# Key layout for the score matmuls built by SBUF-to-SBUF DMA, a narrower query/key split tile, and batched loads of expert offsets

A Trainium2 kernel in raw Bass, reviewed for correctness before it was run.

## The reference

~~~python
import numpy as np
import jax
import jax.numpy as jnp
def _softmax(x, axis=-1):
    return jax.nn.softmax(x, axis=axis)
def _gelu(x):
    return jax.nn.gelu(x, approximate=True)
def _silu(x):
    return jax.nn.silu(x)
def _sigmoid(x):
    return jax.nn.sigmoid(x)
def _layernorm(x, axis=-1, eps=1e-05):
    m = jnp.mean(x, axis=axis, keepdims=True)
    v = jnp.var(x, axis=axis, keepdims=True)
    return (x - m) / jnp.sqrt(v + eps)
def _scatter_add(tgt, idx, src, axis=0):
    return tgt.at[idx].add(src)
def _segment_sum(src, seg, n):
    return jax.ops.segment_sum(src, seg, n)
kernel_name = 'mk_sandwich_d1_jaxref_r4_da72ca'
def setup_inputs(seed: int=0):
    np.random.seed(seed)
    _w = jnp.asarray
    def _L0_attn_setup():
        import jax, jax.numpy as jnp
        import numpy as np
        DIM = 256
        DIM_HEAD = 64
        HEADS = DIM // DIM_HEAD
        B, N = (2, 512)
        LN_EPS = 1e-05
        RMS_EPS = 1e-08
        def _rmsnorm(x, gamma):
            d = x.shape[-1]
            norm = jnp.linalg.norm(x, axis=-1, keepdims=True) * d ** (-0.5)
            return x / jnp.maximum(norm, RMS_EPS) * gamma
        def _layernorm(x, gamma, beta):
            mu = jnp.mean(x, axis=-1, keepdims=True)
            var = jnp.var(x, axis=-1, keepdims=True)
            return (x - mu) * jax.lax.rsqrt(var + LN_EPS) * gamma + beta
        key = jax.random.key(seed)
        ks = jax.random.split(key, 8)
        s = DIM ** (-0.5)
        return {'x': jax.random.normal(ks[0], (B, N, DIM), dtype=jnp.float32), 'ln_gamma': jnp.ones((DIM,), jnp.float32), 'ln_beta': jnp.zeros((DIM,), jnp.float32), 'q_gamma': jnp.ones((DIM_HEAD,), jnp.float32), 'k_gamma': jnp.ones((DIM_HEAD,), jnp.float32), 'w_q': jax.random.normal(ks[1], (DIM, DIM), jnp.float32) * s, 'w_k': jax.random.normal(ks[2], (DIM, DIM), jnp.float32) * s, 'w_v': jax.random.normal(ks[3], (DIM, DIM), jnp.float32) * s, 'w_o': jax.random.normal(ks[4], (DIM, DIM), jnp.float32) * s, 'b_o': jnp.zeros((DIM,), jnp.float32)}
    _L0_attn_in = _L0_attn_setup()
    def _L0_ffn_setup():
        import jax, jax.numpy as jnp
        import numpy as np
        B, S, H, E = (2, 2048, 256, 8)
        SCALE = 0.5
        key = jax.random.key(seed)
        k1, k2 = jax.random.split(key)
        x = jax.random.normal(k1, (B, S, H), dtype=jnp.float32)
        gate_w = jax.random.normal(k2, (E, H), dtype=jnp.float32) * 0.02
        coeff = SCALE * (1.0 + 0.05 * jnp.arange(E, dtype=jnp.float32))
        expert_w = coeff[:, None, None] * jnp.eye(H, dtype=jnp.float32)
        return {'x': x, 'gate_w': gate_w, 'expert_w': expert_w}
    _L0_ffn_in = _L0_ffn_setup()
    _d = {'L0_attn_x': _L0_attn_in['x'], 'L0_attn_ln_gamma': _L0_attn_in['ln_gamma'], 'L0_attn_ln_beta': _L0_attn_in['ln_beta'], 'L0_attn_q_gamma': _L0_attn_in['q_gamma'], 'L0_attn_k_gamma': _L0_attn_in['k_gamma'], 'L0_attn_w_q': _L0_attn_in['w_q'], 'L0_attn_w_k': _L0_attn_in['w_k'], 'L0_attn_w_v': _L0_attn_in['w_v'], 'L0_attn_w_o': _L0_attn_in['w_o'], 'L0_attn_b_o': _L0_attn_in['b_o'], 'L0_ffn_gate_w': _L0_ffn_in['gate_w'], 'L0_ffn_expert_w': _L0_ffn_in['expert_w']}
    _x0 = _d['L0_attn_x']
    _d['L0_attn_x'] = jax.random.normal(jax.random.fold_in(jax.random.key(seed), 1), (2, 2048, 256), dtype=_x0.dtype)
    del _x0
    return _d
def reference(L0_attn_x, L0_attn_ln_gamma, L0_attn_ln_beta, L0_attn_q_gamma, L0_attn_k_gamma, L0_attn_w_q, L0_attn_w_k, L0_attn_w_v, L0_attn_w_o, L0_attn_b_o, L0_ffn_gate_w, L0_ffn_expert_w):
    def _L0_attn_ref(x, ln_gamma, ln_beta, q_gamma, k_gamma, w_q, w_k, w_v, w_o, b_o):
        import jax, jax.numpy as jnp
        import numpy as np
        DIM = 256
        DIM_HEAD = 64
        HEADS = DIM // DIM_HEAD
        B, N = (2, 512)
        LN_EPS = 1e-05
        RMS_EPS = 1e-08
        def _rmsnorm(x, gamma):
            d = x.shape[-1]
            norm = jnp.linalg.norm(x, axis=-1, keepdims=True) * d ** (-0.5)
            return x / jnp.maximum(norm, RMS_EPS) * gamma
        def _layernorm(x, gamma, beta):
            mu = jnp.mean(x, axis=-1, keepdims=True)
            var = jnp.var(x, axis=-1, keepdims=True)
            return (x - mu) * jax.lax.rsqrt(var + LN_EPS) * gamma + beta
        h, dh = (HEADS, DIM_HEAD)
        xn = _layernorm(x, ln_gamma, ln_beta)
        def proj(w):
            y = xn @ w.T
            b, n, _ = y.shape
            return y.reshape(b, n, h, dh).transpose(0, 2, 1, 3)
        q = proj(w_q)
        k = proj(w_k)
        v = proj(w_v)
        qn = _rmsnorm(q, q_gamma) * dh ** (-0.5)
        kn = _rmsnorm(k, k_gamma)
        sim = jnp.einsum('bhid,bhjd->bhij', qn, kn)
        attn = jax.nn.softmax(sim, axis=-1)
        out = jnp.einsum('bhij,bhjd->bhid', attn, v)
        b, _, n, _ = out.shape
        out = out.transpose(0, 2, 1, 3).reshape(b, n, h * dh)
        return out @ w_o.T + b_o
    def _L0_ffn_ref(x, gate_w, expert_w):
        import jax, jax.numpy as jnp
        import numpy as np
        B, S, H, E = (2, 2048, 256, 8)
        SCALE = 0.5
        scores = jnp.einsum('bsh,eh->bse', x, gate_w)
        chosen = jnp.argmax(scores, axis=-1)
        onehot = jax.nn.one_hot(chosen, gate_w.shape[0], dtype=x.dtype)
        expert_out = jnp.einsum('bsh,efh->bsef', x, expert_w)
        return x + jnp.einsum('bsef,bse->bsf', expert_out, onehot)
    x = L0_attn_x
    x = x + _layernorm(_L0_attn_ref(_layernorm(x, axis=-1), L0_attn_ln_gamma, L0_attn_ln_beta, L0_attn_q_gamma, L0_attn_k_gamma, L0_attn_w_q, L0_attn_w_k, L0_attn_w_v, L0_attn_w_o, L0_attn_b_o), axis=-1)
    x = x + _layernorm(_L0_ffn_ref(_layernorm(x, axis=-1), L0_ffn_gate_w, L0_ffn_expert_w), axis=-1)
    return x
_drawn_inputs = setup_inputs
def setup_inputs(seed=0):
    import zlib
    import numpy as np
    out = dict(_drawn_inputs(seed))
    spreads = {'L0_attn_ln_gamma': (1.0, 0.2),
     'L0_attn_ln_beta': (0.0, 0.1),
     'L0_attn_q_gamma': (1.0, 0.2),
     'L0_attn_k_gamma': (1.0, 0.2),
     'L0_attn_b_o': (0.0, 0.1)}
    factors = {}
    for name, (base, spread) in spreads.items():
        noise = np.random.default_rng([zlib.crc32(name.encode()), seed]).standard_normal(out[name].shape)
        drawn = base * np.exp(spread * noise) if base else spread * noise
        out[name] = jnp.asarray(drawn.astype(out[name].dtype))
    for name, factor in factors.items():
        out[name] = (out[name] * factor).astype(out[name].dtype)
    return out
~~~

## The kernel before

This version passed the check below.

Parts that the change does not touch are left out, as marked.

~~~python
import math
from contextlib import ExitStack
import concourse.bass as bass
from concourse import mybir
def build(nc, x, wqkvT, woT, weT, wgT, ln_gamma, ln_beta, q_gamma, k_gamma, b_o, out):
    f32, f32r, u32 = mybir.dt.float32, mybir.dt.float32r, mybir.dt.uint32
    f16, bf16 = mybir.dt.float16, mybir.dt.bfloat16
    ALU, ACT, AX = mybir.AluOpType, mybir.ActivationFunctionType, mybir.AxisListType
    P = 128
    NB, N, D = x.shape
    DH = q_gamma.shape[0]
    H = D // DH
    KH = D // P
    NE = wgT.shape[1]
    NT = N // P
    TG = 4
    NG = NT // TG
    QB = 1024
    NQB = N // QB
    QT = QB // P
    BANK = 512
    STEPS = NQB * NT
    LAG = 6
    OUT = 2
    NEF, NHI, NLO = 6, 6, 4
    VW = DH + 1 + DH
    VS = VW + 1
    LN_OPS = 2 * TG + 1
    LN_EPS, RMS_EPS = 1e-5, 1e-8
    KSCALE = 32.0
    QMAX = 512.0
    TOP = 10.5
    NTOK = NB * N
    RW = D + 3
    NPG = NTOK // P + NE - 1
    NSL = 2 * -(-NPG // 2)
    NPR = NSL // 2
    PASSES = [(0, 0, 4), (1, 0, 2), (1, 2, 3), (1, 3, 4)]
    GATE, PAGE = 5, 18
    MAGIC = 2.0 ** 23
    TIDS = NE + 9
    NOT, NU = 6, 4
    DG = D + NE
    NP = NT // 2
    with ExitStack() as ctx:
        def sb(name, shape, dt):
            return ctx.enter_context(nc.sbuf_tensor(name, shape, dt))
        def sem(name):
            return ctx.enter_context(nc.semaphore(name))
        x_all = sb("x_all", [P, NT, D], f32)
        wqkv_h, wqkv_l = (sb(n, [P, KH, 3 * D + NE], f32r) for n in ("wqkv_h", "wqkv_l"))
        wo_h, wo_l = (sb(n, [P, KH, DG], f32r) for n in ("wo_h", "wo_l"))
# ... lines 53 to 64 left out
        XT = NT - (NEF - 4) * QB // D
        whole = [e_f[:, i, :] for i in range(4)]
        whole += [x_all[:, XT + i * TG:XT + (i + 1) * TG, :].rearrange("p t d -> p (t d)") for i in range(NEF - 4)]
        high = [e_h[:, i, :] for i in range(4)] + [e_x[:, i, :] for i in range(2)]
        low = [e_l[:, i, :] for i in range(NLO)]
        wo_T = e_f32[:, 2048:2048 + KH * D].rearrange("p (k n) -> p k n", k=KH)
        bo_T = e_f32[:, 2048 + KH * D:2048 + KH * D + KH]
        sq = [e_f32[:, (2 + i) * 2 * D:(3 + i) * 2 * D] for i in range(2)]
        e_l16 = e_l[:, :, :].rearrange("p s n -> p (s n)")
        qk_n = [e_l16[:, i * 4 * D:(i + 1) * 4 * D].bitcast(f32) for i in range(2)]
        e_h16 = e_h[:, :, :].rearrange("p s n -> p (s n)")
        xhat = e_h16[:, 0:2 * TG * D].bitcast(f32).rearrange("p (t d) -> p t d", d=D)
        qk_s = [a[:, 2048:2048 + 6 * H * DH].rearrange("p (h c) -> p h c", h=2 * H)
                for a in (e_h16, e_l16)]
        q_sq = e_h16[:, 3584:3584 + 2 * D].bitcast(f32)
        k32 = k_T[:, :, :].rearrange("p a n -> p (a n)").bitcast(f32)
        attn = attn_x1[:, 0:NT * D].rearrange("p (t h d) -> p t h d", t=NT, h=H)
        heads_out = attn_x1[:, 0:NT * D].rearrange("p (t d) -> p t d", t=NT)
        x1_all = attn_x1[:, :].rearrange("p (t d) -> p t d", d=RW)
        q32 = q_T[:, :].bitcast(f32)
        e_l32 = e_l16.bitcast(f32)
        IN_K = 2 * H * N // 2 // (2 * RW)
# ... lines 87 to 129 left out
        dump = [e_f32[:, i * D:(i + 1) * D] for i in range(4)]
        def scratch(at, shape, rows=P):
            n = math.prod(shape)
            a = e_f2[0:rows, at:at + n]
            return a.rearrange("p (a b) -> p a b", b=shape[1]) if len(shape) == 2 else a
        MT = TG * max(gb - ga for _, ga, gb in PASSES)
# ... lines 136 to 138 left out
        TABLE = 4 * MT * NE + 5 * NE + MT
# ... lines 140 to 157 left out
        banks = ctx.enter_context(nc.psum_tensor("banks", [P, 8 * BANK], f32))
        def bank(i, n=1):
            return banks[:, i * BANK:(i + n) * BANK]
        ps_S = [bank(2 * i, 2) for i in range(3)]
        ps_O = bank(6, 2).rearrange("p (b c) -> p b c", c=BANK)[:, :, 0:QT // 2 * (DH + 1)].rearrange(
            "p b (q c) -> p b q c", c=DH + 1)
        ps_T = bank(0, 2).rearrange("p (k c) -> p k c", k=KH)
        ps_QK = [bank(2), bank(3)]
        ps_V = [bank(4)[:, 0:D], bank(5)[:, 0:D]]
        ps_VG = [bank(4)[:, 0:DG], bank(5)[:, 0:DG]]
        ps_TQ = bank(6).bitcast(f16)[:, 0:H * P]
        ps_TK = bank(7).bitcast(f16)[:, 0:2 * H * P]
        ps_Y = [[bank(2 + i % 2 * 2 + t)[:, 0:DG] for t in range(2)] for i in range(NP)]
        ps_R = bank(6)[:, D:D + (MT + 1) * NE].rearrange("p (t e) -> p t e", e=NE)
        ps_TX = [bank(i).rearrange("p (k t c) -> p k t c", k=KH, t=2) for i in range(2)]
        ps_U = [bank(2 + i).rearrange("p (t c) -> p t c", t=2) for i in range(NU)]
        ps_T3 = [bank(i).rearrange("p (k t c) -> p k t c", k=KH, t=2) for i in range(2)]
        ps_WT = bank(6).rearrange("p (k n) -> p k n", k=KH)
        ps_BT = bank(7)[:, 0:KH]
        ps_WG = bank(7)[:, 16:16 + KH * NE].rearrange("p (k e) -> p k e", k=KH)
        ps_BG = bank(7)[0:3, 64:64 + NE]
# ... lines 179 to 183 left out
        WSLOTS = NT // 2 // KH
# ... lines 185 to 189 left out
        CQ, CESC, CV, CIV = (c_[:, i:i + 1] for i in range(4))
        tmp = [c_[:, i:i + 1] for i in range(4, 16)]
        def sems(names):
            return [sem("s_" + n) for n in names.split()]
        s_x, s_small, s_wq, s_wo, s_we, s_init, s_sc = (sem("s_" + n) for n in "x small wq wo we init sc".split())
        s_rt = [sem(f"s_rt{i}") for i in range(NPR)]
        s_o = [sem(f"s_o{i}") for i in range(NOT)]
        s_wx = [sem(f"s_wx{i}") for i in range(NE // 2)]
        s_cast = [sem(f"s_cast{i}") for i in range(NHI)]
        s_id, s_ones, s_wf, s_qg, s_q2 = sems("id ones wf qg q2")
        s_xr, s_xw, s_tid, s_wI, s_wl2 = sems("xr xw tid wI wl2")
        s_prep, s_const, s_ws, s_woc, s_wgc, s_bc, s_wm, s_b2, s_bq, s_wl = sems("prep const ws woc wgc bc wm b2 bq wl")
        s_dve, s_dq, s_eps, s_xh, s_ys, s_ss, s_qkn, s_lo, s_vl, s_qe, s_qs, s_mxD, s_nb = sems("dve dq eps xh ys ss qkn lo vl qe qs mxD nb")
        s_El, s_Oev, s_root = sems("El Oev root")
        s_rl, s_al, s_k1, s_x1, s_b1, s_k2, s_base, s_gs, s_hot, s_pg, s_tab = sems("rl al k1 x1 b1 k2 base gs hot pg tab")
        s_hl, s_uk, s_fin = sems("hl uk fin")
        s_prepA, s_wh, s_bh, s_wt, s_sd, s_yh, s_sq, s_vh, s_nr, s_hi, s_ke, s_mx = sems("prepA wh bh wt sd yh sq vh nr hi ke mx")
        s_E, s_EhA, s_ah, s_y2, s_r1, s_r2, s_xn, s_weh = sems("E EhA ah y2 r1 r2 xn weh")
        s_hh, s_us, s_ur, s_warm, s_baseA = sems("hh us ur warm baseA")
# ... lines 209 to 212 left out
        rows_d = nc.dram_tensor("rows_d", (NSL * P, RW), f32).ap()
        def spread(ap, axis, n):
# ... lines 215 to 217 left out
            return ap.to_broadcast(shape)
        def tiles(q):
            return min(2, NPG - 2 * q)
        def act_bases(q):
            return q % 2 == 0 and tiles(q) == 2
        def bases(q, by_act):
            return sum(act_bases(i) if by_act else tiles(i) - act_bases(i) for i in range(q + 1))
        def swapped(at):
            return at * P // BANK % 2
        def groups(body):
            for gi in range(NG):
                body(gi, first=gi == 0, last=gi == NG - 1)
        ALL = H * STEPS
        END = 3
        def act_casts(s):
            return s % ALL >= ALL - END or s % 8 == 7
        def dma_casts(s):
            return not act_casts(s)
        def expert_at(s):
# ... lines 237 to 246 left out
        def _(sp):
            sp.dma_start(x_all[:, 0:TG, :], x_d[:, 0:TG, :]).then_inc(s_x, 16)
            sp.dma_start(raw_wqkv, wqkvT.rearrange("(k p) n -> p k n", p=P)).then_inc(s_wq, 16)
            sp.dma_start(raw_wg[:, :, :], wgT.rearrange("(k p) n -> p k n", p=P)).then_inc(s_small, 16)
            for dst, src in ((qg_row, q_gamma), (kg_row, k_gamma)):
                sp.dma_start(dst[:, :], src.partition_broadcast(P)).then_inc(s_small, 16)
            sp.dma_start(bo_row[:, :], b_o.partition_broadcast(3)).then_inc(s_small, 16)
            sp.dma_start(raw_wo, woT.rearrange("(k p) n -> p k n", p=P)).then_inc(s_wo, 16)
            for gi in range(1, NG):
                sp.wait_ge(s_x, gi * 16)
                sp.dma_start(x_all[:, gi * TG:(gi + 1) * TG, :], x_d[:, gi * TG:(gi + 1) * TG, :]).then_inc(s_x, 16)
            sp.wait_ge(s_tid, TIDS)
            sp.dma_start(rows_d.rearrange("(s p) w -> p s w", p=P).bitcast(u32), spread(absent[:, :], 1, NSL)).then_inc(s_init, 16)
            weT_k = weT.rearrange("(k p) (e d) -> p k e d", p=P, d=D)
            sp.wait_ge(s_xh, KH * WSLOTS)
            for k in range(KH):
                sp.dma_start(raw_we[:, k], weT_k[:, k, 0:WSLOTS]).then_inc(s_we, 16)
            for e in range(WSLOTS, NE):
                sp.wait_ge(s_wl2, KH * (e - WSLOTS + 1))
                sp.dma_start(raw_we[:, :, e - WSLOTS, :], weT_k[:, :, e]).then_inc(s_wx[e - WSLOTS], 16)
            for e in range(WSLOTS, NE):
                sp.wait_ge(s_wl2, KH * (e + 1))
                for k in range(KH):
                    at = k * WSLOTS + e - WSLOTS
                    sp.dma_start(x_all[:, at, :], x_d[:, at, :]).then_inc(s_xw, 16)
            for b in range(0, NB):
                for i in range(NEF - 4):
                    at = XT + i * TG
                    sp.wait_ge(s_El, max(s for s in range((b + 1) * ALL) if s % ALL % NEF == 4 + i) + 1)
                    sp.dma_start(x_all[:, at:at + TG, :], x_d[:, b * NT + at:b * NT + at + TG, :]).then_inc(s_xr, 16)
                for gi in range(NG if b + 1 < NB else 0):
                    g = (b + 1) * NG + gi
                    sp.wait_ge(s_xn, (g - NG + 1) * TG)
                    sp.wait_ge(s_xr, (b + 1) * (NEF - 4) * 16)
                    sp.wait_ge(s_x, g * 16)
                    sp.dma_start(x_all[:, gi * TG:(gi + 1) * TG, :], x_d[:, g * TG:(g + 1) * TG, :]).then_inc(s_x, 16)
            sp.wait_ge(s_sc, NB * NT * 16)
            for q in range(NPR):
                sp.dma_start(rt[q], rows_d[q * 2 * P:(q + 1) * 2 * P, :].rearrange("(t p) w -> p t w", p=P)).then_inc(s_rt[q], 16)
            for i in range(NOT):
                sp.wait_ge(s_o[i], sum(tiles(q) for q in range(i, NPR, NOT)) * 16)
        @block.gpsimd
        def _(pool):
# ... lines 290 to 295 left out
            for i in range(2 * H):
                pool.memset(rcol[:, i:i + 1], 1.0 if i < H else 1.0 / KSCALE).then_inc(s_ones, 1)
            pool.memset(v_mm[:, :, DH:DH + 1], 1.0).then_inc(s_ones, 1)
            pool.wait_ge(s_id, 2)
# ... lines 300 to 309 left out
            pool.tensor_scalar(lower[:, :], line_no[:, :], -1.0, None, ALU.max).then_inc(s_id, 1)
            pool.tensor_scalar(third[:, :], line_no[:, :], 1.0, 0.0, ALU.add, ALU.min).then_inc(s_id, 1)
            pool.wait_ge(s_wh, KH + 1)
            pool.tensor_tensor(wqkv_l[:, :, 3 * D:], raw_wg[:, :, :], wqkv_h[:, :, 3 * D:].bitcast(f32), ALU.subtract).then_inc(s_wf, 1)
# ... lines 314 to 391 left out
        def _(act):
# ... lines 393 to 397 left out
            def prepare():
# ... lines 399 to 406 left out
                act.wait_ge(s_wgc, 1)
                act.activation(wqkv_h[:, :, 3 * D:], raw_wg[:, :, :], ACT.Copy).then_inc(s_wh, 1)
                act.activation(ones3[:, :], ones[:, :], ACT.Copy).then_inc(s_bh, 1)
            def prepare_bias():
                act.wait_ge(s_bq, 1)
                act.activation(bq_hi, ps_BQ, ACT.Copy).then_inc(s_bh, 1)
                act.wait_ge(s_prep, 6)
                act.activation(tmp[7], tmp[6], ACT.Sqrt).then_inc(s_prepA, 1)
            def transposed_output_weights():
                act.wait_ge(s_woc, 3)
                act.activation(wo_h[:, :, 0:D], raw_wo, ACT.Copy).then_inc(s_wh, 1)
                act.wait_ge(s_WT, 1)
                act.activation(wo_T, ps_WT, ACT.Copy).then_inc(s_wt, 1)
                act.activation(bo_T, ps_BT, ACT.Copy).then_inc(s_wt, 1)
            def gate_of_output():
                act.wait_ge(s_WG, 1)
                act.activation(wo_h[:, :, D:], ps_WG, ACT.Copy).then_inc(s_wh, 1)
                act.activation(bo_hi[:, D:], ps_BG, ACT.Copy).then_inc(s_wh, 1)
                act.wait_ge(s_bc, 3)
                act.activation(bo_hi[:, 0:D], boc[:, :], ACT.Copy).then_inc(s_wh, 1)
            for b in range(0, NB):
                def root(g):
# ... lines 429 to 431 left out
                def high_y(g):
# ... lines 433 to 435 left out
                    if g // NG * NP > 0:
                        act.wait_ge(s_Y, g // NG * NP)
                    act.activation(y_both[g % 2][0][:, :, :], ps_T, ACT.Copy).then_inc(s_yh, 1)
                def squares(n, at, t):
                    act.wait_ge(s_P, n + 1)
# ... lines 441 to 443 left out
                    act.activation(v_mm[:, at * H:(at + 1) * H, 0:DH], ps_V[t % 2].rearrange("p (h d) -> p h d", h=H),
                                   ACT.Copy, scale=CV).then_inc(s_vh, 1)
                    act.activation(x_gate[:, at, :], ps_VG[t % 2][:, D:], ACT.Copy,
                                   scale=sd[:, n // TG % 2, t:t + 1]).then_inc(s_vh, 1)
# ... lines 448 to 451 left out
                                   bias=wmean[:, w:w + 1]).then_inc(s_weh, 1)
                def norms(n):
                    act.wait_ge(s_ss, n + 1)
                    act.activation(nr[:, :], ss[:, :], ACT.Sqrt, scale=1.0 / DH).then_inc(s_nr, 1)
                def high_qk(n, t):
                    qn, qs = qk_n[t % 2], qk_s[t % 2]
                    act.wait_ge(s_qg, n + 1)
                    if n - 1 > 0:
                        act.wait_ge(s_T2, n - 1)
                    for first, at in ((0, 2 * DH), (H, 0)) if swapped(n % NT) else ((0, 0), (H, 2 * DH)):
                        act.activation(qs[:, first:, at:at + DH], qn[:, first * DH:].rearrange("p (h d) -> p h d", d=DH), ACT.Copy).then_inc(s_hi, 1)
                def move_q(n, at):
                    if n == 0:
                        act.wait_ge(s_wf, 2)
                    act.wait_ge(s_T2, n + 1)
                    act.activation(q_T[:, :].rearrange("p (h n) -> p h n", h=H)[:, :, at * P:(at + 1) * P],
                                   ps_TQ.rearrange("p (h n) -> p h n", h=H), ACT.Copy).then_inc(s_qe, 1)
                def move_k(n, at):
                    act.wait_ge(s_T2, n + 1)
                    act.activation(k_T[:, :, :].rearrange("p a (h n) -> p h a n", h=H)[:, :, :, at * P:(at + 1) * P],
                                   ps_TK.rearrange("p (h a n) -> p h a n", h=H, a=2), ACT.Copy).then_inc(s_ke, 1)
                def root_of_largest():
                    act.wait_ge(s_mxB, b * NQB + 1)
                    act.activation(top[:, :], ps_mB[0], ACT.Sqrt).then_inc(s_mx, 1)
                def a_act(gi, first=False, last=False):
                    g = b * NG + gi
                    for t in range(TG):
                        n, at = g * TG + t, gi * TG + t
                        squares(n, at, t)
                        if not (first and t < 1):
# ... lines 482 to 504 left out
                def exp_step(hh, h, k):
                    s = hh * STEPS + k
                    if s == b * ALL + 1:
                        act.wait_ge(s_ss, end)
                    if s == b * ALL or s == b * ALL + NT:
                        act.wait_ge(s_nb, 2 * (b * NQB + k // NT) + 2)
# ... lines 511 to 516 left out
                def round_step(j):
                    act.wait_ge(s_PV, j - NHI + 1)
                    act.wait_ge(s_E, j + 1)
                    act.activation(high[j % ALL % NHI], whole[j % ALL % NEF], ACT.Copy).then_inc(s_EhA, 1)
                def bias_of(h, qb):
                    return nbias[:, qb, h:h + 1]
                def head_act(b, h):
# ... lines 524 to 630 left out
        def _(dve):
# ... lines 632 to 708 left out
            for b in range(0, NB):
                def group_stats(g, gi):
                    dve.wait_ge(s_x, g * 16 + 16)
                    for t in range(TG):
                        dve.bn_stats(st[:, t, :], x_all[:, gi * TG + t, :]).then_inc(s_dve, 1)
                    dve.wait_ge(s_dve, g * LN_OPS + TG)
                    for t in range(TG):
                        dve.bn_aggr(mv[:, t, :], st[:, t, :]).then_inc(s_dve, 1)
                def group_normal(g, gi):
                    dve.wait_ge(s_sd, g + 1)
                    dve.reciprocal(rs[:, :], sd[:, g % 2, :]).then_inc(s_dve, 1)
# ... lines 720 to 737 left out
                def normal_qk(n, t):
                    dve.wait_ge(s_nr, n + 1)
                    dve.scalar_tensor_tensor(out=nm[:, :], in0=nr[:, :], scalar=RMS_EPS, in1=rcol[:, :],
                                             op0=ALU.max, op1=ALU.mult).then_inc(s_dq, 1)
                    dve.wait_ge(s_dq, 2 * n + 1)
                    dve.reciprocal(rn[:, :], nm[:, :]).then_inc(s_dq, 1)
                    dve.wait_ge(s_dq, 2 * n + 2)
                    if n - 1 > 0:
                        dve.wait_ge(s_lo, n - 1)
                    if 2 * n - 2 > 0:
                        dve.wait_ge(s_hi, 2 * n - 2)
                    if n - 1 > 0:
                        dve.wait_ge(s_q2, n - 1)
                    dve.tensor_tensor(qk_n[t % 2].rearrange("p (h d) -> p h d", d=DH),
                                      ps_QK[t % 2].rearrange("p (h d) -> p h d", d=DH),
                                      spread(rn[:, :], 2, DH), ALU.mult).then_inc(s_qkn, 1)
                def low_qk(n, at, t):
                    dve.wait_ge(s_hi, 2 * n + 2)
                    qs = qk_s[t % 2]
                    hi = 2 * DH * swapped(at)
                    dve.tensor_tensor(qs[:, :, DH:2 * DH], qk_n[t % 2].rearrange("p (h d) -> p h d", d=DH),
                                      qs[:, :, hi:hi + DH], ALU.subtract).then_inc(s_lo, 1)
                    dve.wait_ge(s_q2, n + 1)
                    dve.tensor_reduce(qn2[:, at:at + 1, :].rearrange("p o h -> p (o h)"),
                                      q_sq[:, :].rearrange("p (h d) -> p h d", d=DH), AX.X, ALU.add).then_inc(s_qs, 1)
                def expert_mean(w):
                    e, k = w // KH, w % KH
                    dve.wait_ge(s_wI, w + 1)
                    dve.tensor_reduce(wesum[:, w:w + 1], raw_we[:, k, e % WSLOTS, :], AX.X, ALU.add).then_inc(s_wm, 1)
                    dve.wait_ge(s_wm, 2 * w + 1)
                    dve.tensor_scalar(wmean[:, w:w + 1], wesum[:, w:w + 1], -1.0 / D, None, ALU.mult).then_inc(s_wm, 1)
                def low_expert(w):
# ... lines 770 to 772 left out
                    dve.scalar_tensor_tensor(out=we_l[:, k, cols], in0=raw_we[:, k, e % WSLOTS, :], scalar=wmean[:, w:w + 1],
                                             in1=we_h[:, k, cols].bitcast(f32), op0=ALU.add, op1=ALU.subtract).then_inc(s_wl2, 1)
                def a_dve(gi, first=False, last=False):
                    g = b * NG + gi
                    for t in range(TG):
# ... lines 778 to 798 left out
                        if last and t == 2:
                            bias(0)
                def largest(qb):
                    c, half = b * NQB + qb, QT * (qb + 1)
                    dve.wait_ge(s_qs, b * NT + half)
                    dve.tensor_reduce(qmx[:, :], qn2[:, half - QT:half, :].rearrange("p t h -> p h t"), AX.X, ALU.max).then_inc(s_mxD, 1)
                def largest_diagonal(qb):
                    c = b * NQB + qb
                    dve.wait_ge(s_mxT, c + 1)
                    dve.tensor_reduce(qmT[:, :], ps_mT[qb], AX.X, ALU.max).then_inc(s_mxD, 1)
                    dve.wait_ge(s_mxD, 3 * c + 2)
                    dve.tensor_scalar(qmD[:, :], ident[0:H, 0:H], qmT[:, 0:1], None, ALU.mult).then_inc(s_mxD, 1)
                def largest_out(qb):
                    c = b * NQB + qb
                    dve.wait_ge(s_mxB, c + 1)
                    dve.tensor_copy(top[:, :], ps_mB[qb]).then_inc(s_root, 1)
                def root_of_largest(qb):
                    dve.wait_ge(s_root, 9 * b + 1)
                    dve.tensor_scalar(root2[:, :].bitcast(u32), top[:, :].bitcast(u32), 0.5, 532487680.0, ALU.mult, ALU.add).then_inc(s_root, 1)
                    for i in range(2):
# ... lines 819 to 824 left out
                        if i == 0:
                            dve.wait_ge(s_root, 9 * b + 5)
                            dve.tensor_scalar(root2[:, :], root2[:, :], 0.5, None, ALU.mult).then_inc(s_root, 1)
                def bias(qb):
                    c = b * NQB + qb
                    if qb == 0:
# ... lines 831 to 835 left out
                    dve.wait_ge(s_nb, 2 * c + 1)
                    dve.tensor_scalar(nbias[:, qb, :], nbias[:, qb, :], CESC, TOP, ALU.mult, ALU.add).then_inc(s_nb, 1)
                def move_q(n, at):
                    dve.wait_ge(s_T2, n + 1)
                    dve.tensor_copy(q_T[:, :].rearrange("p (h n) -> p h n", h=H)[:, :, at * P:(at + 1) * P],
                                    ps_TQ.rearrange("p (h n) -> p h n", h=H)).then_inc(s_qe, 1)
                if b == 0:
                    group_stats(0, 0)
# ... lines 844 to 853 left out
                low_qk(end - 1, NT - 1, NT - 1)
                move_q(end - 2, NT - 2)
                largest(1)
                move_q(end - 1, NT - 1)
                largest_diagonal(1)
                def parts(hh, h, k):
                    s = hh * STEPS + k
                    if s < b * ALL + 2:
                        dve.wait_ge(s_q2, end - 1 + k)
                        dve.wait_ge(s_hi, 2 * (end - 1 + k))
                    if s == b * ALL + 2:
                        dve.wait_ge(s_T2, end)
                    if s - NLO + 1 > 0:
                        dve.wait_ge(s_PV, s - NLO + 1)
                    if act_casts(s):
                        dve.wait_ge(s_EhA, casts(act_casts, s))
                    else:
                        dve.wait_ge(s_cast[s % ALL % NHI], 16 * slot_casts(s))
                    dve.tensor_tensor(low[s % ALL % NLO], whole[s % ALL % NEF], high[s % ALL % NHI], ALU.subtract).then_inc(s_El, 1)
                def move_out(h, qb):
                    unit = (b * H + h) * NQB + qb
                    dve.wait_ge(s_PV, unit * NT + NT)
# ... lines 876 to 883 left out
                def low_attention(i):
# ... lines 885 to 888 left out
                    dve.tensor_tensor(lo[:, :, at:at + 2 * P].rearrange("p k (t c) -> p k t c", t=2), ps_T3[i % 2],
                                      hi[:, :, at:at + 2 * P].rearrange("p k (t c) -> p k t c", t=2).bitcast(f32), ALU.subtract).then_inc(s_al, 1)
                def head_dve(b, h):
                    hh = b * H + h
# ... lines 893 to 1085 left out
        def _(pe):
# ... lines 1087 to 1097 left out
            def bias_rows():
                pe.wait_ge(s_wq, 16)
                for c0, c1 in ((0, 2 * D), (2 * D, 3 * D)):
                    ins = products(ps_BQ[:, c0:c1], [(spread(bet[:, k], 1, 3), raw_wqkv[:, k, c0:c1]) for k in range(KH)])
                ins.then_inc(s_bq, 1)
            def transposed_output_weights():
                pe.wait_ge(s_b2, 3)
# ... lines 1105 to 1109 left out
                for n in range(KH):
                    ins = pe.matmul(ps_BT[:, n:n + 1], boc[0:1, n * P:(n + 1) * P], ones[0:1, 0:1], start=True, stop=True)
                ins.then_inc(s_WT, 1)
            def gate_of_output():
                pe.wait_ge(s_wt, 2)
                for k in range(KH):
                    products(ps_WG[:, k, :], [(wo_T[:, n, k * P:(k + 1) * P], raw_wg[:, n, :]) for n in range(KH)])
                ins = products(ps_BG, [(spread(bo_T[:, n], 1, 3), raw_wg[:, n, :]) for n in range(KH)])
                ins.then_inc(s_WG, 1)
            def transpose_group(g, done):
                for k in range(KH):
                    for t in range(TG):
                        ins = pe.transpose(ps_T[:, k, t * P:(t + 1) * P], xhat[:, t, k * P:(k + 1) * P], ident[:, :])
                ins.then_inc(done, 1)
            def three(t, w_h, w_l, c0, c1, a_h=y_h, a_l=y_l):
                tok = slice(t * P, (t + 1) * P)
# ... lines 1126 to 1141 left out
            def transpose_qk(n, t):
                qs = qk_s[t % 2]
                pe.wait_ge(s_lo, n + 1)
                if (sum(pb < b for pb, _, _ in PASSES) - 1) * PAGE + 2 > 0:
                    pe.wait_ge(s_pg, (sum(pb < b for pb, _, _ in PASSES) - 1) * PAGE + 2)
                if n > 0:
                    pe.wait_ge(s_qe, n)
                if n > 0:
                    pe.wait_ge(s_ke, n)
                for h in range(H):
                    at = DH * swapped(n % NT)
                    pe.transpose(ps_TQ[:, h * P:(h + 1) * P], qs[:, h, at:at + 2 * DH], ident16[:, :])
                for h in range(H):
                    for a in range(2):
                        ins = pe.transpose(ps_TK[:, (2 * h + a) * P:(2 * h + a + 1) * P],
                                           qs[:, H + h, a * DH:(a + 2) * DH], ident16[:, :])
                ins.then_inc(s_T2, 1)
            for b in range(0, NB):
                def group_T(g):
                    pe.wait_ge(s_xh, g * TG + TG)
                    if g > 0:
                        pe.wait_ge(s_ys, g)
                    transpose_group(g, s_T)
                def a_pe(gi, first=False, last=False):
                    g = b * NG + gi
                    for t in range(TG):
# ... lines 1168 to 1182 left out
                        if not (first and t < 1) and not (last and t == TG - 1):
                            transpose_qk(n - 1, t - 1)
                def largest_T(qb):
                    c = b * NQB + qb
                    pe.wait_ge(s_mxD, 3 * c + 1)
                    pe.transpose(ps_mT[qb], qmx[:, :], ident[:, :]).then_inc(s_mxT, 1)
                def largest_everywhere(qb):
                    c = b * NQB + qb
                    pe.wait_ge(s_mxD, 3 * c + 3)
                    pe.matmul(ps_mB[qb], ones[0:H, :], qmD[:, :], start=True, stop=True).then_inc(s_mxB, 1)
                if b * H * STEPS > 0:
                    pe.wait_ge(s_E, b * H * STEPS)
                if b == 0:
# ... lines 1196 to 1202 left out
                    pe.wait_ge(s_wf, 1)
                pe.wait_ge(s_ys, b * NG + 1)
                if b * NT - 2 > 0:
                    pe.wait_ge(s_gs, b * NT - 2)
# ... lines 1207 to 1213 left out
                end = b * NT + NT
                def scores(hh, h, *ks):
                    for part in ("cross", "high"):
                        for s in [hh * STEPS + k for k in ks]:
                            qb, j = s % STEPS // NT, s % NT
                            cross = part == "cross"
                            if cross:
                                if s - 2 > 0:
                                    pe.wait_ge(s_E, s - 2)
                            for c in range(QB // BANK):
                                rows = slice(0, P) if cross else slice(c * DH, (c + 1) * DH)
                                at = h * N + qb * QB + c * BANK
                                ins = pe.matmul(ps_S[s % ALL % 3][:, c * BANK:(c + 1) * BANK],
                                                k_T[rows, 1 - c if cross else c, h * N + j * P:h * N + (j + 1) * P],
                                                q_T[rows, at:at + BANK], start=cross, stop=not cross, skip_group_check=True)
                            if not cross:
                                ins.then_inc(s_S, 1)
                def pv(hh, h, k):
                    s = hh * STEPS + k
# ... lines 1233 to 1235 left out
                    for q in range(QT):
# ... lines 1237 to 1244 left out
                        ins = pe.matmul(o, low[s % ALL % NLO][:, at], v[:, 0:DH + 1], start=False, stop=j == NT - 1, skip_group_check=True)
                    ins.then_inc(s_PV, 1)
                def head_pe(b, h):
                    hh = b * H + h
# ... lines 1249 to 1255 left out
                hh = b * H
                pe.wait_ge(s_ke, end - 3)
                pe.wait_ge(s_qe, end - 3)
                pe.wait_ge(s_mx, b + 1)
                scores(hh, 0, 0)
                pe.wait_ge(s_qkn, end)
                scores(hh, 0, 1)
                transpose_qk(end - 2, NT - 2)
                pe.wait_ge(s_vl, end)
                pe.wait_ge(s_vh, 2 * end)
                scores(hh, 0, 2)
                transpose_qk(end - 1, NT - 1)
                scores(hh, 0, 3)
                pe.wait_ge(s_qe, end)
                largest_T(1)
                scores(hh, 0, 4, 5)
                largest_everywhere(1)
                pe.wait_ge(s_ke, end)
                pe.wait_ge(s_root, 9 * b + 1)
                pv(hh, 0, 0)
# ... lines 1276 to 1289 left out
                def project_attention(i):
                    pe.wait_ge(s_al, b * NP + i + 1)
                    if 2 * (b * NP + i - 1) > 0:
                        pe.wait_ge(s_gs if b + 1 < NB else s_x1, 2 * (b * NP + i - 1))
                    for t in range(2):
                        ins = products(ps_Y[i][t], three(i % 2 * 2 + t, wo_h, wo_l, 0, DG, *y_both[i // 2 % 2]) + [(ones3[:, :], bo3[:, :])])
                    ins.then_inc(s_Y, 1)
                def ranks(p):
                    b, ga, gb = PASSES[p]
# ... lines 1299 to 1304 left out
                    for t in range(nt):
                        ins = pe.matmul(ps_R[:, t + 1:nt + 1, :], ones16[:, :], spread(hot[:, t, :], 1, nt - t),
                                        start=False, stop=t == nt - 1, skip_group_check=True)
                    ins.then_inc(s_R, 1)
                def passes(i):
                    for p, (pb, ga, gb) in enumerate(PASSES):
# ... lines 1311 to 1336 left out
                    pe.matmul(bank(7), ident16[:, :], e_h16[:, 0:BANK], start=True, stop=True)
            def rows_T(q):
                pe.wait_ge(s_rt[q], 16)
                if q - 1 > 0:
                    pe.wait_ge(s_hl, q - 1)
                for k in range(KH):
                    for t in range(2):
                        ins = pe.transpose(ps_TX[q % 2][:, k, t, :], rt[q][:, t, k * P:(k + 1) * P], ident[:, :])
                ins.then_inc(s_TX, 1)
            def expert(q):
                first = [pe.value_load(eoff[0:1, 2 * q + t:2 * q + t + 1], min_val=0, max_val=(NE - 1) * D) for t in range(tiles(q))]
                pe.wait_ge(s_hl, q + 1)
                if 2 * (q - NU + 1) > 0:
                    pe.wait_ge(s_fin, 2 * (q - NU + 1))
                for t, w in enumerate(first):
                    at = (q % 2 * 2 + t) * P
                    products(ps_U[q % NU][:, t, :], [(a[:, k, at:at + P], e[:, k, bass.ds(w, D)])
                                                     for a, e in ((y_h, we_h), (y_l, we_h), (y_h, we_l)) for k in range(KH)]).then_inc(s_U, 1)
            pe.wait_ge(s_tab, 5)
            keep_running(12)
            pe.wait_ge(s_sc, NB * NT * 16)
            keep_running(2)
            rows_T(0)
            for q in range(NPR):
                if q + 1 < NPR:
                    rows_T(q + 1)
                if q == 0:
                    keep_running(3)
                expert(q)
def kernel(**inputs):
    import numpy as np
    import concourse.bacc as bacc
    from concourse.bass_utils import run_bass_kernel_spmd
    def get(name):
        return np.asarray(inputs[name])
    we = get("L0_ffn_expert_w")
    arrays = {
        "x": get("L0_attn_x"),
# ... lines 1375 to 1386 left out
    args = [nc.dram_tensor(n, a.shape, mybir.dt.from_np(a.dtype), kind="ExternalInput").ap() for n, a in arrays.items()]
    x = arrays["x"]
    out = nc.dram_tensor("out", x.shape, mybir.dt.from_np(x.dtype), kind="ExternalOutput").ap()
# ... lines 1390 to 1392 left out
~~~

## The change

Each head's key tile is needed in two stackings, high half over low half and the reverse. This version transposes each key tile once, in the orientation its token group already uses, and lets the SP queue produce the other stacking by copying the two 64-partition halves across. That halves the key transposes, halves the PSUM evacuation of keys, and needs one rounding copy per tile instead of two. In the expert phase, the page offsets are read into TensorE registers for four page pairs at a time instead of one page at a time.

~~~diff
--- before.py
+++ after.py
@@ -39,8 +39,9 @@
     GATE, PAGE = 5, 18
     MAGIC = 2.0 ** 23
     TIDS = NE + 9
     NOT, NU = 6, 4
+    AHEAD = 4
     DG = D + NE
     NP = NT // 2
     with ExitStack() as ctx:
         def sb(name, shape, dt):
@@ -73,9 +74,9 @@
         e_l16 = e_l[:, :, :].rearrange("p s n -> p (s n)")
         qk_n = [e_l16[:, i * 4 * D:(i + 1) * 4 * D].bitcast(f32) for i in range(2)]
         e_h16 = e_h[:, :, :].rearrange("p s n -> p (s n)")
         xhat = e_h16[:, 0:2 * TG * D].bitcast(f32).rearrange("p (t d) -> p t d", d=D)
-        qk_s = [a[:, 2048:2048 + 6 * H * DH].rearrange("p (h c) -> p h c", h=2 * H)
+        qk_s = [a[:, 2048:2048 + 4 * H * DH].rearrange("p (h c) -> p h c", h=2 * H)
                 for a in (e_h16, e_l16)]
         q_sq = e_h16[:, 3584:3584 + 2 * D].bitcast(f32)
         k32 = k_T[:, :, :].rearrange("p a n -> p (a n)").bitcast(f32)
         attn = attn_x1[:, 0:NT * D].rearrange("p (t h d) -> p t h d", t=NT, h=H)
@@ -165,9 +166,9 @@
         ps_QK = [bank(2), bank(3)]
         ps_V = [bank(4)[:, 0:D], bank(5)[:, 0:D]]
         ps_VG = [bank(4)[:, 0:DG], bank(5)[:, 0:DG]]
         ps_TQ = bank(6).bitcast(f16)[:, 0:H * P]
-        ps_TK = bank(7).bitcast(f16)[:, 0:2 * H * P]
+        ps_TK = bank(7).bitcast(f16)[:, 0:H * P]
         ps_Y = [[bank(2 + i % 2 * 2 + t)[:, 0:DG] for t in range(2)] for i in range(NP)]
         ps_R = bank(6)[:, D:D + (MT + 1) * NE].rearrange("p (t e) -> p t e", e=NE)
         ps_TX = [bank(i).rearrange("p (k t c) -> p k t c", k=KH, t=2) for i in range(2)]
         ps_U = [bank(2 + i).rearrange("p (t c) -> p t c", t=2) for i in range(NU)]
@@ -195,8 +196,9 @@
         s_rt = [sem(f"s_rt{i}") for i in range(NPR)]
         s_o = [sem(f"s_o{i}") for i in range(NOT)]
         s_wx = [sem(f"s_wx{i}") for i in range(NE // 2)]
         s_cast = [sem(f"s_cast{i}") for i in range(NHI)]
+        s_kc = [sem(f"s_kc{i}") for i in range(NG)]
         s_id, s_ones, s_wf, s_qg, s_q2 = sems("id ones wf qg q2")
         s_xr, s_xw, s_tid, s_wI, s_wl2 = sems("xr xw tid wI wl2")
         s_prep, s_const, s_ws, s_woc, s_wgc, s_bc, s_wm, s_b2, s_bq, s_wl = sems("prep const ws woc wgc bc wm b2 bq wl")
         s_dve, s_dq, s_eps, s_xh, s_ys, s_ss, s_qkn, s_lo, s_vl, s_qe, s_qs, s_mxD, s_nb = sems("dve dq eps xh ys ss qkn lo vl qe qs mxD nb")
@@ -223,8 +225,10 @@
         def bases(q, by_act):
             return sum(act_bases(i) if by_act else tiles(i) - act_bases(i) for i in range(q + 1))
         def swapped(at):
             return at * P // BANK % 2
+        def keys(a, rows, gi):
+            return k_T[rows, a, :].rearrange("p (h n) -> p h n", h=H)[:, :, gi * TG * P:(gi + 1) * TG * P]
         def groups(body):
             for gi in range(NG):
                 body(gi, first=gi == 0, last=gi == NG - 1)
         ALL = H * STEPS
@@ -260,8 +264,15 @@
             weT_k = weT.rearrange("(k p) (e d) -> p k e d", p=P, d=D)
             sp.wait_ge(s_xh, KH * WSLOTS)
             for k in range(KH):
                 sp.dma_start(raw_we[:, k], weT_k[:, k, 0:WSLOTS]).then_inc(s_we, 16)
+            def turned_keys(b):
+                for gi in range(NG):
+                    a = swapped(gi * TG)
+                    sp.wait_ge(s_ke, b * NT + (gi + 1) * TG)
+                    sp.dma_start(keys(1 - a, slice(0, DH), gi), keys(a, slice(DH, P), gi)).then_inc(s_kc[gi], 16)
+                    sp.dma_start(keys(1 - a, slice(DH, P), gi), keys(a, slice(0, DH), gi)).then_inc(s_kc[gi], 16)
+            turned_keys(0)
             for e in range(WSLOTS, NE):
                 sp.wait_ge(s_wl2, KH * (e - WSLOTS + 1))
                 sp.dma_start(raw_we[:, :, e - WSLOTS, :], weT_k[:, :, e]).then_inc(s_wx[e - WSLOTS], 16)
             for e in range(WSLOTS, NE):
@@ -269,8 +280,10 @@
                 for k in range(KH):
                     at = k * WSLOTS + e - WSLOTS
                     sp.dma_start(x_all[:, at, :], x_d[:, at, :]).then_inc(s_xw, 16)
             for b in range(0, NB):
+                if b:
+                    turned_keys(b)
                 for i in range(NEF - 4):
                     at = XT + i * TG
                     sp.wait_ge(s_El, max(s for s in range((b + 1) * ALL) if s % ALL % NEF == 4 + i) + 1)
                     sp.dma_start(x_all[:, at:at + TG, :], x_d[:, b * NT + at:b * NT + at + TG, :]).then_inc(s_xr, 16)
@@ -457,20 +470,20 @@
                     qn, qs = qk_n[t % 2], qk_s[t % 2]
                     act.wait_ge(s_qg, n + 1)
                     if n - 1 > 0:
                         act.wait_ge(s_T2, n - 1)
-                    for first, at in ((0, 2 * DH), (H, 0)) if swapped(n % NT) else ((0, 0), (H, 2 * DH)):
-                        act.activation(qs[:, first:, at:at + DH], qn[:, first * DH:].rearrange("p (h d) -> p h d", d=DH), ACT.Copy).then_inc(s_hi, 1)
+                    hi = DH * swapped(n % NT)
+                    act.activation(qs[:, :, hi:hi + DH], qn.rearrange("p (h d) -> p h d", d=DH), ACT.Copy).then_inc(s_hi, 1)
                 def move_q(n, at):
                     if n == 0:
                         act.wait_ge(s_wf, 2)
                     act.wait_ge(s_T2, n + 1)
                     act.activation(q_T[:, :].rearrange("p (h n) -> p h n", h=H)[:, :, at * P:(at + 1) * P],
                                    ps_TQ.rearrange("p (h n) -> p h n", h=H), ACT.Copy).then_inc(s_qe, 1)
                 def move_k(n, at):
                     act.wait_ge(s_T2, n + 1)
-                    act.activation(k_T[:, :, :].rearrange("p a (h n) -> p h a n", h=H)[:, :, :, at * P:(at + 1) * P],
-                                   ps_TK.rearrange("p (h a n) -> p h a n", h=H, a=2), ACT.Copy).then_inc(s_ke, 1)
+                    act.activation(k_T[:, swapped(at), :].rearrange("p (h n) -> p h n", h=H)[:, :, at * P:(at + 1) * P],
+                                   ps_TK.rearrange("p (h n) -> p h n", h=H), ACT.Copy).then_inc(s_ke, 1)
                 def root_of_largest():
                     act.wait_ge(s_mxB, b * NQB + 1)
                     act.activation(top[:, :], ps_mB[0], ACT.Sqrt).then_inc(s_mx, 1)
                 def a_act(gi, first=False, last=False):
@@ -743,20 +756,21 @@
                     dve.reciprocal(rn[:, :], nm[:, :]).then_inc(s_dq, 1)
                     dve.wait_ge(s_dq, 2 * n + 2)
                     if n - 1 > 0:
                         dve.wait_ge(s_lo, n - 1)
-                    if 2 * n - 2 > 0:
-                        dve.wait_ge(s_hi, 2 * n - 2)
+                    if n - 1 > 0:
+                        dve.wait_ge(s_hi, n - 1)
                     if n - 1 > 0:
                         dve.wait_ge(s_q2, n - 1)
                     dve.tensor_tensor(qk_n[t % 2].rearrange("p (h d) -> p h d", d=DH),
                                       ps_QK[t % 2].rearrange("p (h d) -> p h d", d=DH),
                                       spread(rn[:, :], 2, DH), ALU.mult).then_inc(s_qkn, 1)
                 def low_qk(n, at, t):
-                    dve.wait_ge(s_hi, 2 * n + 2)
+                    dve.wait_ge(s_hi, n + 1)
                     qs = qk_s[t % 2]
-                    hi = 2 * DH * swapped(at)
-                    dve.tensor_tensor(qs[:, :, DH:2 * DH], qk_n[t % 2].rearrange("p (h d) -> p h d", d=DH),
+                    hi = DH * swapped(at)
+                    lo = DH - hi
+                    dve.tensor_tensor(qs[:, :, lo:lo + DH], qk_n[t % 2].rearrange("p (h d) -> p h d", d=DH),
                                       qs[:, :, hi:hi + DH], ALU.subtract).then_inc(s_lo, 1)
                     dve.wait_ge(s_q2, n + 1)
                     dve.tensor_reduce(qn2[:, at:at + 1, :].rearrange("p o h -> p (o h)"),
                                       q_sq[:, :].rearrange("p (h d) -> p h d", d=DH), AX.X, ALU.add).then_inc(s_qs, 1)
@@ -859,9 +873,9 @@
                 def parts(hh, h, k):
                     s = hh * STEPS + k
                     if s < b * ALL + 2:
                         dve.wait_ge(s_q2, end - 1 + k)
-                        dve.wait_ge(s_hi, 2 * (end - 1 + k))
+                        dve.wait_ge(s_hi, end - 1 + k)
                     if s == b * ALL + 2:
                         dve.wait_ge(s_T2, end)
                     if s - NLO + 1 > 0:
                         dve.wait_ge(s_PV, s - NLO + 1)
@@ -1148,14 +1162,11 @@
                     pe.wait_ge(s_qe, n)
                 if n > 0:
                     pe.wait_ge(s_ke, n)
                 for h in range(H):
-                    at = DH * swapped(n % NT)
-                    pe.transpose(ps_TQ[:, h * P:(h + 1) * P], qs[:, h, at:at + 2 * DH], ident16[:, :])
+                    pe.transpose(ps_TQ[:, h * P:(h + 1) * P], qs[:, h, :], ident16[:, :])
                 for h in range(H):
-                    for a in range(2):
-                        ins = pe.transpose(ps_TK[:, (2 * h + a) * P:(2 * h + a + 1) * P],
-                                           qs[:, H + h, a * DH:(a + 2) * DH], ident16[:, :])
+                    ins = pe.transpose(ps_TK[:, h * P:(h + 1) * P], qs[:, H + h, :], ident16[:, :])
                 ins.then_inc(s_T2, 1)
             for b in range(0, NB):
                 def group_T(g):
                     pe.wait_ge(s_xh, g * TG + TG)
@@ -1219,8 +1230,10 @@
                             cross = part == "cross"
                             if cross:
                                 if s - 2 > 0:
                                     pe.wait_ge(s_E, s - 2)
+                                if h == 0 and qb == 0 and j % TG == 0:
+                                    pe.wait_ge(s_kc[j // TG], (b + 1) * 32)
                             for c in range(QB // BANK):
                                 rows = slice(0, P) if cross else slice(c * DH, (c + 1) * DH)
                                 at = h * N + qb * QB + c * BANK
                                 ins = pe.matmul(ps_S[s % ALL % 3][:, c * BANK:(c + 1) * BANK],
@@ -1342,10 +1355,13 @@
                 for k in range(KH):
                     for t in range(2):
                         ins = pe.transpose(ps_TX[q % 2][:, k, t, :], rt[q][:, t, k * P:(k + 1) * P], ident[:, :])
                 ins.then_inc(s_TX, 1)
-            def expert(q):
-                first = [pe.value_load(eoff[0:1, 2 * q + t:2 * q + t + 1], min_val=0, max_val=(NE - 1) * D) for t in range(tiles(q))]
+            def offsets(q):
+                return nc.values_load_multi_w_load_instructions(
+                    eoff[0:1, 2 * q:min(2 * (q + AHEAD), NPG)], [mybir.EngineType.PE], min_val=0, max_val=(NE - 1) * D,
+                    skip_runtime_bounds_check_because="the table is masked to (NE - 1) * D where it is made")[1]
+            def expert(q, first):
                 pe.wait_ge(s_hl, q + 1)
                 if 2 * (q - NU + 1) > 0:
                     pe.wait_ge(s_fin, 2 * (q - NU + 1))
                 for t, w in enumerate(first):
@@ -1361,9 +1377,11 @@
                 if q + 1 < NPR:
                     rows_T(q + 1)
                 if q == 0:
                     keep_running(3)
-                expert(q)
+                if q % AHEAD == 0:
+                    loaded = offsets(q)
+                expert(q, loaded[q % AHEAD * 2:q % AHEAD * 2 + tiles(q)])
 def kernel(**inputs):
     import numpy as np
     import concourse.bacc as bacc
     from concourse.bass_utils import run_bass_kernel_spmd
~~~

## The check

The check is the build for the chip, then a run in the instruction-level simulator with its race detector on. The run must end, and the outputs must be finite and agree with the reference within bounds. The ways it can end:

A. it passes
B. a data race: two accesses to the same memory (SBUF, PSUM or DRAM) that nothing orders, a PSUM bank conflict among them
C. a semaphore race: a wait that different increments can meet, or an increment or clear that is not ordered with a wait and can change what the wait sees
D. deadlock or hang: instructions wait on each other for ever, whether the build finds the cycle, the simulator stops, or the run times out
E. NaN or inf turns up in an output or on the way
F. wrong values: finite, but they differ from the reference by more than the check allows
G. a read of memory that was never written or still holds another tile's data, or an access out of bounds
H. the build refuses the kernel: no space, an operand or instruction that the hardware rules do not allow, or a check of the builder such as low-precision accumulation
I. the chip stops the program with an error

## The review, before the run

**Layout of `k_T`.** The score code needs plane 0 as [hi; lo] and plane 1 as [lo; hi].
- With `hi = DH * swapped(...)` and `lo = DH - hi`, an even group is stored [hi, lo] and an odd group [lo, hi].
- One transpose of `qs[:, H + h, :]` gives the plane `swapped(at)`, and `move_k` writes exactly that plane.
- For a = 0, `keys(1 - a, slice(0, DH), gi)` receives rows 64–127 of plane 0, which are lo. Rows 64–127 of plane 1 receive hi.
- For a = 1, plane 0 receives hi on top and lo below.
- Queries keep their former orientation, so cross and high products read the same values as before.

**DMA against ACT and PE on `k_T`.**
- The copy of group gi waits for `s_ke >= b*NT + (gi+1)*TG`, so its four source tiles are written.
- PE waits for `s_kc[j // TG]` at `(b + 1) * 32`. That is two DMAs of 16 per batch, so only full completion satisfies it.
- The wait sits at h = 0, qb = 0, j = 0, 4, 8, 12, ahead of the first cross matmul of each group. PE order covers later heads and qb = 1.
- In batch 1, ACT overwrites `k_T` only after `s_T2`, hence after PE passed all four batch-0 `s_kc` waits. The batch-1 copies follow `s_ke`, hence that same chain. Old DMA reads, DMA writes and matmul reads are all ordered.
- No batch-1 increment can reach `s_kc` before the batch-0 wait for 32 has passed.
- The later `rt` loads that reuse `k_T` follow `s_sc`, which lies after attention.

**Deadlock on the SP queue.** This place deserves the least trust, because `turned_keys(0)` now holds SP until `s_ke` = 16, ahead of the `s_wx` loads.
- `s_ke` = 16 needs `transpose_qk(end - 1)`, which PE issues after score steps 0–2. Those need only `s_kc[0]`, which needs `s_ke` = 4. Steps 4 and 5 need `s_kc[1]`, which needs 8.
- `s_wx` is first needed for expert piece 8. The first four experts' loads are issued before `turned_keys(0)`. `expert_at(s)` is indexed by attention step, so piece 8 should come after the last key move. Its body is not shown, which leaves a small doubt.
- In batch 1, `turned_keys(1)` comes after the x loads of groups 4–7. Phase A of batch 1 cannot finish without those loads, so SP has arrived in time.

**`s_hi` counts, now one per tile.**
- `normal_qk` waits n−1, meaning tile n−2 has been read from the same `qk_n` slot.
- `low_qk` waits n+1.
- `parts` waits `end - 1 + k`, which is 15 and 16 in batch 0 and 31 and 32 in batch 1. The total is 32.
- A forgotten doubled wait in unshown code would hang. The visible readers are all converted, and PE's `transpose_qk` waits `s_lo`.

**Overlays.** `qk_s` is 1024 fp16 wide, columns 2048–3071, so it fits slot 2 of `e_h` and of `e_l`. `q_sq` at 3584 stays clear. The `s_T2` wait at step 2 still guards the `e_l` slot. Both halves of each `qs` row are written before PE passes `s_lo`, so nothing unwritten is read.

**PSUM.** `ps_TK` shrinks to 512 fp16 in bank 7, and PE still waits `s_ke >= n` before rewriting it. The transposes write even, contiguous runs.

**DMA shape.** Both sides are [64, 4, 512] fp16 with 1 KiB runs. The partition comes from dim 0 only, and descriptors per engine are few. The four new semaphores leave the total, counted from the visible names, under the 256 per core that the Trainium skill's overview gives, of which some are reserved.

**Offsets.** NPG is 39, so the batches start at q = 0, 4, 8, 12, 16, and the last slice `32:39` holds seven values. q = 19 takes `loaded[6:7]`, matching `tiles(19)` = 1. All loads follow `s_tab >= 5`. Eight values stay live in PE registers instead of two. The remaining risk is the builder call's signature, its return order or a register limit.

**Numerics.** The DMA moves bits unchanged, so the score operands equal the former ones.

Chances: A 80, B 4, C 2, D 5, E 1, F 2, G 1, H 4, I 1.

Forecast: A.

## The result

The version passed the check. It also gave the right result on a Trainium2 chip.

## Which parts matter

Each of these was run through the same check:

- the change without its part at lines 264 to 462 (from `for e in range(WSLOTS, NE):`) of the kernel before: was refused by the build ("IndexError: slice (Some(128), Some(192), None) for dimension 2 is out of range [0, 128] for [128, 8, 128] /   line 507, in _: groups(a_act) /   line 233, in groups: body(gi, first=gi == 0, last=gi == NG - 1)")
- the change without its part at lines 471 to 748 (from `act.activation(k_T[:, :, :].rearrange("p a (h n) -> p h a n", h=H)[:, `) of the kernel before: was refused by the build ("AssertionError: activation free size mismatch: AP[0] has 1024 elements per partition, AP[1] has 512 elements per partition /   line 516, in _: groups(a_act) /   line 233, in groups: body(gi, first=gi == 0, last=gi == NG - 1)")
- the change without its part at lines 755 to 1157 (from `dve.wait_ge(s_hi, 2 * n + 2)`) of the kernel before: was refused by the build ("IndexError: slice (Some(128), Some(192), None) for dimension 2 is out of range [0, 128] for [128, 8, 128] /   line 865, in _: groups(a_dve) /   line 233, in groups: body(gi, first=gi == 0, last=gi == NG - 1)")

## Why

The simulator with its race detector passed the version, and a chip gave the right result. What follows traces in the code why the riskiest places hold.

**Where the second stacking comes from.** Group gi is written by `move_k` into plane `swapped(at)` only. `turned_keys` fills the other plane by crossing the two 64-partition halves. For an even group plane 0 is [hi; lo], so plane 1 receives lo on rows 0–63 and hi on rows 64–127. For an odd group the same two copies give plane 0 hi on top. In `scores`, the cross product for c reads plane `1 - c` and the high product reads rows `c * DH` to `(c + 1) * DH` of plane c. Both meet the operands of the earlier version. Copying half to the same half would have paired hi with hi and lo with lo in the cross products that read the copied plane, giving wrong values (not run).

**DMA against PE.** Each group has its own semaphore, two copies of 16 per batch, and PE waits `pe.wait_ge(s_kc[j // TG], (b + 1) * 32)` before the first cross matmul of that group. Later heads and qb = 1 follow in PE order. The high products of odd groups at c = 0 and of even groups at c = 1 read copied bytes too, and they come after the cross part. The DMA page of the Trainium skill says that transfers in flight on one semaphore can fill each other's counts. A single semaphore with a running threshold would therefore not have shown which group had landed.

**Order of the wait on PE.** In PE code order `scores(hh, 0, 0)` stands before `transpose_qk(end - 2, NT - 2)` and `transpose_qk(end - 1, NT - 1)`.
- Of the `s_kc` semaphores the first needs only `s_kc[0]`, hence `s_ke` = 4, and PE has already waited for `end - 3` = 13.
- Step 4 needs `s_ke` = 8 and step 8 needs 12.
- Step 12 needs 16, and by then the transpose of tile 15 stands earlier in PE code.

Waiting for all four groups at step 0 would have held PE for `s_ke` = 16, whose last transposes PE had not yet issued: a deadlock (not run).

**Place on the SP queue.** `turned_keys(0)` stands after the loads of the first four experts and before those on `s_wx`. `turned_keys(1)` stands after the x loads of groups 4 to 7, which its keys need. Ahead of those loads it would have waited for keys made from x not yet loaded (not run).

**Reuse across batches.** ACT rewrites `k_T` in batch 1 after `s_T2`. PE raises its batch-1 counts only after passing the batch-0 `s_kc` waits and issuing the batch-0 matmuls in order. The batch-1 copies follow `s_ke`, so they follow the same chain.

**Halved `s_hi`.** `high_qk` now adds one per tile. `normal_qk` waits n − 1, so tile n − 2 has been read by ACT from its `qk_n` slot. `low_qk` waits n + 1, and `parts` waits 15 and 16, then 31 and 32. By count, the old `2 * n - 2` would ask for 4 at tile 3 when only tiles 0 to 2 had raised the semaphore (not run).

**Offsets.** NPG is 39, so batches begin at q = 0, 4, 8, 12 and 16. The last slice holds seven values, and q = 19 takes `loaded[6:7]`. All loads follow `pe.wait_ge(s_tab, 5)`.

**What the runs settle.** All three runs with a part left out stopped at the build. Two still sliced columns 128 to 192 of a `[128, 8, 128]` view, and the third copied 512 elements into 1024. They show that `high_qk` and `low_qk` must change with the narrow `qk_s`, and `move_k` with the narrow `ps_TK`. None reached execution, so no run tests the `s_kc` waits, the SP order or the `s_hi` counts one by one. The batched offset loads were not left out in any run. `expert_at`, the work between `s_qkn` and `s_qg`, and the table behind `eoff` are left out above.

## On a chip

The simulator's DMA timing is its own, so its pass alone leaves open when the half-crossing copies land on silicon. The Trainium skill's DMA page makes the full semaphore count the sign that data has landed, and the code waits for exactly that. The chip result shown was right, but it shows neither how often it was run nor whether the change is faster.

## The review in hindsight

The forecast was right. The deciding step was the trace of the SP queue: "Those need only `s_kc[0]`, which needs `s_ke` = 4", set against `transpose_qk(end - 1)`, which PE issues after score steps 0 to 2. The batch-1 argument, that no copy can start before PE has passed the batch-0 waits, closed the reuse of `k_T` in the same way.

One step was left short. The review followed score steps 0 to 2 and 4 to 5 but did not write out step 12, the first whose `s_kc` wait needs `s_ke` = 16. The visible order closes it on PE's side: `transpose_qk(end - 1, NT - 1)` stands before `scores(hh, 0, 3)`. The doubts it kept, about `expert_at` and the builder's register call, lay in code that is not printed; the passing build and run answered them.

## What to carry to other kernels

When a DMA takes over a copy that a compute engine used to make, check three orders: its source is written, its reader waits for the full count, and the next writer of either side comes after both. Use one completion semaphore per piece in flight, and check in the reader's code order that no wait asks for a piece whose producer that same engine has yet to issue. When a layout narrows, every slice and copy size of the old layout must move with it: here three partial versions were refused at the build.
